# A change to a kernel

A Trainium2 kernel in Tile for eight cores. Each change is traced through the code before it is run; then its result is given, and at the end why.

## The inputs

From the reference program:

~~~python
kernel_name = 'mk_xattn_seq_d1_seqx_r4_f74cc1'
~~~

The reference program's inputs, by name, type and shape, before any split over the cores:

~~~text
x: bfloat16 [128, 128, 256]
ctx_1024: bfloat16 [128, 128, 256]
mask_BxSxS2_fk0: bfloat16 [128, 128, 128]
L0_xattn_Wq: bfloat16 [256, 256]
L0_xattn_bq: bfloat16 [256]
L0_xattn_Wk: bfloat16 [256, 256]
L0_xattn_bk: bfloat16 [256]
L0_xattn_Wv: bfloat16 [256, 256]
L0_xattn_bv: bfloat16 [256]
L0_xattn_Wo: bfloat16 [256, 256]
L0_xattn_bo: bfloat16 [256]
L0_xattn_Wg: bfloat16 [256, 256]
L0_xattn_bg: bfloat16 [256]
L0_xattn_W1: bfloat16 [1024, 256]
L0_xattn_b1: bfloat16 [1024]
L0_xattn_W2: bfloat16 [256, 1024]
L0_xattn_b2: bfloat16 [256]
L0_xattn_g1: bfloat16 [256]
L0_xattn_be1: bfloat16 [256]
L0_xattn_g2: bfloat16 [256]
L0_xattn_be2: bfloat16 [256]
~~~

## The kernel

This version passes the check below. Parts that the changes do not touch are left out, as marked.

~~~python
import numpy as np
import ml_dtypes
import concourse.bass as bass
import concourse.tile as tile
from concourse import mybir
from concourse.libnrt import PhysicalAddress
from concourse.replica_groups import get_dma_mask_from_physical, logical_to_physical_core_id
BF = mybir.dt.bfloat16
F32 = mybir.dt.float32
ALU = mybir.AluOpType
ACTF = mybir.ActivationFunctionType
N_CORES = 8
NB = 16
GB = 4
NG = NB // GB
S = 128
D = 256
H = 16
# ... lines 19 to 24 left out
def _tables():
    p = np.arange(128)
    ident = np.eye(128, dtype=np.float32)
# ... lines 28 to 32 left out
    tb = np.concatenate([ident, sel.reshape(128, 512), i32], axis=1).astype(ml_dtypes.bfloat16)
    even = ((p // 16) % 2 == 0).astype(np.float32)
    tf = np.stack([even, 1 - even], axis=1).astype(np.float32)
    return tb, tf
class Task:
    __slots__ = ("eng", "dur", "emit", "deps", "prio", "acq", "ready", "start", "end", "done", "own")
    def __init__(self, eng, dur, emit, deps, prio, acq):
        self.eng, self.dur, self.emit, self.deps, self.prio, self.acq = eng, dur, emit, deps, prio, acq
        self.ready = self.start = self.end = None
        self.done, self.own = False, None
class Plan:
    LAT = 0.13
    def __init__(self, bufs):
        self.tasks, self.bufs = [], bufs
        self.hold = {}
        self.rel = {}
    def add(self, eng, dur, emit, deps=(), prio=0.0, acq=()):
        engs = {eng: dur} if isinstance(eng, str) else dict(eng)
        t = Task(engs, dur, emit, [d for d in deps if d is not None], prio, acq)
        self.tasks.append(t)
        return t
    def release(self, buf, key, tasks):
        self.rel.setdefault((buf, key), []).extend(tasks)
    def run(self):
        free = {}
        todo = list(self.tasks)
        opened = {b: [] for b in self.bufs}
        while todo:
            cands = []
            for t in todo:
                if not all(d.done for d in t.deps):
                    continue
                r, ok = 0.0, True
                for b, key in t.acq:
                    if len(opened[b]) >= self.bufs[b]:
                        old = self.rel[(b, opened[b][-self.bufs[b]])]
                        if not all(q.done for q in old):
                            ok = False
                            break
                        r = max([r] + [q.end + self.LAT for q in old])
                if not ok:
                    continue
                for e, du in t.eng.items():
                    rr = r
                    for d in t.deps:
                        rr = max(rr, d.end + (0.0 if d.own == e and e == "PE" else self.LAT))
                    cands.append((max(rr, free.get(e, 0.0)), e, du, t))
            assert cands, "plan is stuck"
            best = {}
            for c in cands:
                e = c[1]
                if e not in best or c[0] < best[e]:
                    best[e] = c[0]
            e = min(best, key=lambda k: best[k])
            lim = best[e] + TOL.get(e, 0.0)
            pick = min((c for c in cands if c[1] == e and c[0] <= lim), key=lambda c: (c[3].prio, c[0]))
            s, e, du, t = pick
            if len(t.eng) > 1:
                alt = min((c for c in cands if c[3] is t), key=lambda c: c[0] + c[2])
                s, e, du, t = alt
            t.start, t.end, t.done, t.own = s, s + du, True, e
            free[e] = t.end
            for b, key in t.acq:
                opened[b].append(key)
            todo.remove(t)
            t.emit(e) if t.emit else None
TOL = {"PE": 0.15, "A": 0.2, "D": 0.2, "P": 0.1}
PIECES = {g: [[0, 1, 2, 3]] for g in range(NG)}
PIECES[NG - 1] = [[0, 1], [2], [3]]
def kernel(tc, ins, outs):
    nc = tc.nc
    out = outs[0]
    x, ctx, mask = ins["x"], ins["ctx_1024"], ins["mask_BxSxS2_fk0"]
    W = {k[len("L0_xattn_"):]: v for k, v in ins.items() if k.startswith("L0_xattn_")}
    tb, tf = _tables()
    tb_d = nc.inline_tensor(tb, name="tbl_b")
    tf_d = nc.inline_tensor(tf, name="tbl_f")
    ENG = {"A": nc.scalar, "D": nc.vector, "P": nc.gpsimd}
    AD, MU = ALU.add, ALU.mult
    from contextlib import ExitStack
    with ExitStack() as es:
        cp = es.enter_context(tc.tile_pool(name="const", bufs=1))
        io = es.enter_context(tc.tile_pool(name="io", bufs=1))
        wk = es.enter_context(tc.tile_pool(name="work", bufs=2))
        ps = es.enter_context(tc.tile_pool(name="psum", bufs=1, space=bass.MemoryType.PSUM))
        xt = [io.tile([128, GB, D], BF, name=f"x{g}") for g in range(NG)]
        ct = [io.tile([128, GB, D], BF, name=f"c{g}") for g in range(NG)]
        mR = [io.tile([128, GB, 4, S], BF, name=f"mr{g}") for g in range(NG)]
        recv = [io.tile([128, N_CORES - 1, GB, D], BF, name=f"recv{g}") for g in range(NG)]
        cb = cp.tile([128, 672], BF, name="cb")
        cf = cp.tile([128, 2], F32, name="cf")
        ident = cb[:, 0:128]
        sel = cb[:, 128:640].rearrange("p (j t) -> p j t", j=4)
        i32 = cb[:, 640:672]
        wn = {n: cp.tile([128, 2, 256], BF, name="n" + n) for n in ["Wq", "Wk", "Wv", "Wo", "Wg"]}
        nW = cp.tile([128, 8 * 512], BF, name="nW")
        nW1 = nW[:, 0:2048].rearrange("p (o i) -> p o i", o=8)
        nW2 = nW[:, 2048:4096].rearrange("p (o i) -> p o i", o=2)
        hTt = [cp.tile([128, 8, 512], BF, name="hT0"), nW[:].rearrange("p (f s) -> p f s", f=8)]
        vsets = [[("bq", 2), ("bk", 2), ("g1", 2), ("be1", 2)], [("bv", 2), ("g2", 2), ("be2", 2), ("b1", 8)]]
        vrow = [cp.tile([32, 128], BF, name=f"vrow{i}") for i in range(2)]
        cols = [cp.tile([128, 16], F32, name=f"cols{i}") for i in range(2)]
        vof, nrow = {}, []
        for i, vs in enumerate(vsets):
            o = 0
            for nme, n in vs:
                vof[nme] = (i, o, n)
# ... lines 140 to 148 stand in the diff
            t = L[name] = Task({}, 0, None, [], 0, ())
            t.done, t.end, t.own = True, clock[0], "dma"
        def load_vec(nme, eng):
            i, o, n = vof[nme]
            load(nme, eng, vrow[i][o:o + n, :], W[nme][:].rearrange("(r c) -> r c", c=128), 0.05)
        def load_w(nme, eng):
            load(nme, eng, wn[nme][:], W[nme][:, :].rearrange("(o p) i -> p o i", p=128), 0.4)
        def load_x(g, eng):
            load(f"x{g}", eng, xt[g][:], x[g * GB:(g + 1) * GB].rearrange("b s d -> s b d"), 0.8)
        def load_c(g, eng):
            load(f"c{g}", eng, ct[g][:], ctx[g * GB:(g + 1) * GB].rearrange("b s d -> s b d"), 0.8)
        def load_m(g, eng):
            for r in range(4):
# ... lines 162 to 169 stand in the diff
        load("cf", sy, cf[:], tf_d[:, :], 0.05)
        load_w("Wk", sc)
        load_m(0, sy)
        load_w("Wv", sy)
        load_w("Wo", sy)
        for n, _ in vsets[1]:
            load_vec(n, sy)
        load_w("Wg", sy)
        load_c(0, sy)
        for i, nme in enumerate(["bo", "bg", "b2"]):
            load(nme, sy, bcast[:, i, :], W[nme][:].partition_broadcast(128), 0.2)
        load_x(1, sy)
        load_m(1, sy)
        load_c(1, sy)
        load("W1", sy, nW1, W["W1"][:, :].rearrange("(o p) i -> p o i", p=128), 1.5)
        load("W2", sy, nW2, W["W2"][:, :].rearrange("(o p) i -> p o i", p=128), 1.5)
        for g in range(2, NG):
            load_x(g, sy)
            load_m(g, sy)
            load_c(g, sy)
        mhalf = cp.tile([128, GB], F32, name="mhalf")
        nc.gpsimd.memset(mhalf[:], -0.5)
        NM = 2
        nmt = [cp.tile([128, 4, 32], BF, name=f"nm{i}") for i in range(NM)]
        vt = [cp.tile([128, GB, H, 17], BF, name=f"v{i}") for i in range(2)]
        for t in nmt:
            nc.gpsimd.memset(t[:], 0.0)
        for t in vt:
            nc.gpsimd.memset(t[:, :, :, 16:17], 1.0)
        c1 = cp.tile([128, 256], F32, name="c1")
        b2f = cp.tile([128, 256], F32, name="b2f")
        bq4 = cp.tile([128, 2], F32, name="bq4")
        bvb = cp.tile([128, 2, 128], BF, name="bvb")
        wT = {n: cp.tile([128, 2, 256], BF, name="T" + n) for n in wn}
        w1T = cp.tile([128, 2, 1024], BF, name="w1T")
        w2T = cp.tile([128, 8, 256], BF, name="w2T")
        def col(nme, c):
            i, o, _ = vof[nme]
            return cols[i][:, o + c:o + c + 1]
        def mmt(dt=F32):
            return ps.tile([128, 512 if dt == F32 else 1024], dt, name="mm" if dt == F32 else "mmb", tag="mm", bufs=2)
        def copy(e, o_, i_):
            if e == "A":
                nc.scalar.copy(out=o_, in_=i_)
            else:
                ENG[e].tensor_copy(out=o_, in_=i_)
        def affine(e, o_, i_, scale, bias):
            if e == "A":
                nc.scalar.activation(out=o_, in_=i_, func=ACTF.Identity, scale=scale, bias=bias)
            else:
                ENG[e].tensor_scalar(out=o_, in0=i_, scalar1=scale, scalar2=bias, op0=MU, op1=AD)
        uid = [0]
        def unit(pe_dur, pe, evacs, deps, prio, buf="mm", dt=F32):
            uid[0] += 1
            key, box = uid[0], {}
            def em(e):
                if buf == "mm":
                    box["t"] = mmt(dt)
                elif buf == "tr":
                    box["t"] = ps.tile([128, 1024], BF, name="tr")
# ... lines 230 to 243 stand in the diff
            _, ev = unit(0.1, pe, [({"D": 0.1}, lambda e, t, i=i: copy(e, cols[i][:, 0:nrow[i]], t[:, 0:nrow[i]]), ())],
                         [L["cb"]] + [L[n] for n, _ in vsets[i]], -20 + i, buf="tr")
            T["cols", i] = ev[0]
        T["bq4"] = add("D", 0.1, lambda e: nc.vector.tensor_scalar(out=bq4[:], in0=cols[0][:, 0:2], scalar1=0.25,
                                                                   scalar2=None, op0=MU), [T["cols", 0]], -19)
        for pr, n in enumerate(["Wq", "Wk", "Wv", "Wo", "Wg"]):
            def pe(t, n=n):
                v = t[:, 0:512].rearrange("p (d o) -> p d o", d=2)
                for oc in range(2):
                    for dc in range(2):
                        nc.tensor.transpose(v[:, dc, oc * 128:(oc + 1) * 128],
                                            wn[n][:, oc, dc * 128:(dc + 1) * 128], ident)
            _, ev = unit(0.35, pe, [({"A": 0.48, "D": 0.35},
                                     lambda e, t, n=n: copy(e, wT[n][:].rearrange("p d o -> p (d o)"), t[:, 0:512]), ())],
                         [L["cb"], L[n]], -18 + pr if pr < 3 else -2 + pr * 0.1, dt=BF)
            T[n] = ev[0]
        def bv_cols(e):
            for c in range(2):
                nc.vector.tensor_copy(out=bvb[:, c, :], in_=col("bv", c).to_broadcast([128, 128]))
        t = add("D", 0.3, bv_cols, [T["cols", 1]], -1.5)
        def pe_c1(t):
            for c in range(2):
                nc.tensor.matmul(t[:, 0:256], lhsT=bvb[:, c, :], rhs=wT["Wo"][:, c, :], start=(c == 0), stop=(c == 1))
        def ev_c1(e, t):
            nc.vector.tensor_tensor(out=c1[:], in0=t[:, 0:256], in1=bcast[:, 0, :], op=AD)
            nc.vector.tensor_tensor(out=c1[:], in0=c1[:], in1=bcast[:, 1, :], op=AD)
        _, ev = unit(0.27, pe_c1, [({"D": 0.8}, ev_c1, [L["bo"], L["bg"]])], [t, T["Wo"]], -1.4)
        T["c1"] = ev[0]
        T["b2f"] = add("P", 0.4, lambda e: nc.gpsimd.tensor_copy(out=b2f[:], in_=bcast[:, 2, :]), [L["b2"]], 1.0)
        T["w1"], T["w2"] = [], []
        for dc in range(2):
            def pe(t, dc=dc):
                for oc in range(8):
                    nc.tensor.transpose(t[:, oc * 128:(oc + 1) * 128], nW1[:, oc, dc * 128:(dc + 1) * 128], ident)
            _, ev = unit(0.55, pe, [({"A": 0.9, "D": 0.6}, lambda e, t, dc=dc: copy(e, w1T[:, dc, :], t[:]), ())],
                         [L["W1"]], 4.2 + dc * 0.3, dt=BF)
            T["w1"].append(ev[0])
        for hf in range(2):
            def pe(t, hf=hf):
                v = t[:].rearrange("p (f o) -> p f o", f=4)
                for f in range(4):
                    for oc in range(2):
                        nc.tensor.transpose(v[:, f, oc * 128:(oc + 1) * 128],
                                            nW2[:, oc, (hf * 4 + f) * 128:(hf * 4 + f + 1) * 128], ident)
            _, ev = unit(0.55, pe, [({"A": 0.9, "D": 0.6},
                                     lambda e, t, hf=hf: copy(e, w2T[:, hf * 4:(hf + 1) * 4, :].rearrange("p f o -> p (f o)"), t[:]), ())],
                         [L["W2"]], 5.0 + hf * 0.3, dt=BF)
            T["w2"].append(ev[0])
        tiles = {}
        def ln_stats(src, mv):
            bs = wk.tile([128, 6], F32, name="bs", bufs=4)
            nc.vector.bn_stats(out=bs[:], in_=src)
            nc.vector.bn_aggr(out=mv, in_=bs[:])
        def ln_rstd(mv, rn, nb):
            g_ = nc.gpsimd
            g_.tensor_scalar(out=rn[:, :, 0], in0=mv[:, :, 1], scalar1=1.0, scalar2=EPS, op0=MU, op1=AD)
            g_.tensor_tensor(out=rn[:, :, 0], in0=rn[:, :, 0], in1=mhalf[:, 0:nb], op=ALU.pow)
            for b in range(nb):
                g_.tensor_scalar(out=rn[:, b, 1:2], in0=mv[:, b, 0:1], scalar1=rn[:, b, 0:1], scalar2=-1.0, op0=MU, op1=MU)
        def get(name, g, shape, dt, bufs=2):
            k = (name, g)
            if k not in tiles:
# ... lines 306 to 407 stand in the diff
            tok = slice(b * S, (b + 1) * S)
            prio = float(n)
            ch = -50.0 + n
            def s_tiles():
                return [ps.tile([128, 4, 128], F32, name=f"s{r}") for r in range(4)]
            def p1(e):
                sp = cur["s1", n] = s_tiles()
                for r in range(4):
                    for j in range(4):
                        nc.tensor.matmul(sp[r][32 * j:32 * j + 32, :, :], lhsT=i32[RG[r], :],
                                         rhs=mR[g][RG[r], b, j, :].unsqueeze(1).to_broadcast([32, 4, 128]),
                                         start=True, stop=False, skip_group_check=True)
                for j in range(4):
                    c, q = j // 2, j % 2
# ... lines 422 to 428 stand in the diff
                    if r == 0:
                        cur["mx", n] = wk.tile([128, 4, 4], F32, name="mx")
                    nc.vector.tensor_reduce(out=cur["mx", n][:, r, :], in_=cur["s1", n][r][:], axis=mybir.AxisListType.X,
                                            op=ALU.max, negate=True)
                mxs.append(add("D", 0.6, em, [t1] + mxs[-1:], ch))
            plan.release("s", (1, n), mxs)
            def nm_(e):
                nm, mx = nmt[n % NM], cur["mx", n]
                nc.vector.tensor_copy(out=nm[:, :, 0:4], in_=mx[:])
                nc.vector.tensor_tensor(out=nm[:, :, 4:8], in0=mx[:], in1=nm[:, :, 0:4], op=ALU.subtract)
            tn = add("D", 0.32, nm_, mxs, ch - 1)
            def p2a(e):
                sp = cur["s2", n] = s_tiles()
                for j in range(4):
                    for r in range(4):
                        nc.tensor.matmul(sp[r][:, :, 32 * j:32 * j + 32], lhsT=mR[g][RG[r], b, j, :],
                                         rhs=i32[RG[r], :].unsqueeze(1).to_broadcast([32, 4, 32]),
                                         start=(j == 0), stop=False, skip_group_check=True)
                for j in range(4):
                    c, q = j // 2, j % 2
                    for r in range(4):
                        nc.tensor.matmul(sp[r][:, j, :], lhsT=tiles["kT", g][RG[r], c, tok],
                                         rhs=tiles["qT", g][RG[r], c, q, tok], start=False, stop=False, skip_group_check=True)
            t2 = add("PE", 0.7, p2a, mxs, ch - 1, [("s", (2, n))])
            T["p2a", n] = t2
            def ev_m(e, t):
                mT = cur["mT", n] = wk.tile([128, 128], BF, name="mT")
                copy(e, mT[:], t[:, 0:128])
            _, ev = unit(0.1, lambda t: nc.tensor.transpose(t[:, 0:128], nmt[n % NM][:].rearrange("p r k -> p (r k)"), ident),
                         [({"A": 0.16, "D": 0.14}, ev_m, ())], [tn], ch - 1.5, buf="tr")
            def p2b(e):
                sp = cur["s2", n]
                for j in range(4):
                    for r in range(4):
                        pr = slice(32 * r, 32 * r + 8)
                        nc.tensor.matmul(sp[r][:, j, :], lhsT=sel[pr, j, :], rhs=cur["mT", n][pr, :],
                                         start=False, stop=True, skip_group_check=True)
            t3 = add("PE", 0.35, p2b, [t2, ev[0]], ch - 1)
            es_ = []
            for r in range(4):
                def em(e, r=r):
                    if r == 0:
                        cur["P", n] = wk.tile([128, 4, 4, 128], BF, name="P")
                    nc.scalar.activation(out=cur["P", n][:, r], in_=cur["s2", n][r][:], func=ACTF.Exp)
                es_.append(add("A", 0.48, em, [t3, T.get(("pv", n - 2))] + es_[-1:], ch - 1))
            plan.release("s", (2, n), es_)
            def pv(t):
                P = cur["P", n]
                pvv = t[:, 0:272].rearrange("p (h k) -> p h k", k=17)
                for r in range(4):
                    for j in range(4):
                        h = (j // 2) * 8 + r * 2 + (j % 2)
                        nc.tensor.matmul(pvv[:, h, :], lhsT=P[:, r, j, :], rhs=vt[g % 2][:, b, h, :], start=True, stop=True)
            def norm(e, t):
                pvv = t[:, 0:272].rearrange("p (h k) -> p h k", k=17)
                rc = wk.tile([128, H], F32, name="rc")
# ... lines 485 to 491 stand in the diff
                ohf = cur["oh", n][:].rearrange("p h k -> p (h k)")
                for c in range(2):
                    nc.tensor.transpose(t[:, c * 128:(c + 1) * 128], ohf[:, c * 128:(c + 1) * 128], ident)
            def ev_o(e, t):
                oT = cur["oT", n] = wk.tile([128, 2, 128], BF, name="oT")
                copy(e, oT[:].rearrange("p c s -> p (c s)"), t[:, 0:256])
            p, ev = unit(0.15, ot, [({"A": 0.27, "D": 0.2}, ev_o, [T.get(("o", n - 2))])], [ev[0]], prio + 0.6, buf="tr")
            T["ot", n] = p
            def o_(t):
                for c in range(2):
                    nc.tensor.matmul(t[:, 0:256], lhsT=tiles["cT", g][:, c, tok], rhs=wT["Wg"][:, c, :], start=(c == 0), stop=False)
                for c in range(2):
                    nc.tensor.matmul(t[:, 0:256], lhsT=cur["oT", n][:, c, :], rhs=wT["Wo"][:, c, :], start=False, stop=(c == 1))
# ... lines 505 to 511 stand in the diff
                cur["mv2", n] = wk.tile([128, 1, 2], F32, name="mv2")
                ln_stats(tiles["tg", g][:, b, :], cur["mv2", n][:, 0, :])
            s2 = add("D", 0.55, st2, ev, prio + 1.2)
            def rs2(e):
                cur["rn2", n] = wk.tile([128, 1, 2], F32, name="rn2")
                ln_rstd(cur["mv2", n], cur["rn2", n], 1)
            r2 = add("P", 1.0, rs2, [s2], prio + 1.2)
            def xh2(e):
                rn = cur["rn2", n]
                affine(e, get("xh2", g, [128, GB, D], BF)[:, b, :], tiles["tg", g][:, b, :], rn[:, 0, 0:1], rn[:, 0, 1:2])
            T["xh2", n] = add({"D": 0.25}, 0, xh2, [r2] + T.get(("x2pe", g - 2), []), prio + 1.4)
            T["tb", n] = add("P", 0.7, lambda e: nc.gpsimd.tensor_tensor(out=tiles["tg", g][:, b, :], in0=tiles["tg", g][:, b, :],
                                                                         in1=b2f[:], op=AD), [T["xh2", n], T["b2f"]], prio + 1.6)
        def stage_c(g, bs):
            nb, b0 = len(bs), bs[0]
            base = 4 * (g + 1)
            last = g == NG - 1
            cs = slice(b0 * S, (b0 + nb) * S)
            W_ = nb * S
            def pe_x(t):
                v = t[:, 0:2 * W_].rearrange("p (c b s) -> p c b s", c=2, b=nb)
# ... lines 533 to 543 stand in the diff
            relu = []
            for f0 in range(0, 8, fpb):
                def pe(t, f0=f0):
                    for i in range(fpb):
# ... lines 548 to 564 stand in the diff
            ys = []
            for b in bs:
                def pe(t, b=b):
                    for f in range(8):
                        nc.tensor.matmul(t[:, 0:256], lhsT=hTt[g % 2][:, f, b * S:(b + 1) * S],
# ... lines 570 to 576 stand in the diff
            add("P", 0.5, lambda e: send(g, b0, nb), ys, base + 5)
        npiece = sum(len(v) for v in PIECES.values())
        with tc.collective(replica_groups=[list(range(N_CORES))], shared_outs=[r[:] for r in recv], sems=npiece) as cc:
            sent = [0]
            def send(g, b, nb):
                sem = cc.sems[sent[0]]
                sent[0] += 1
                mine, got = ct[g][:, b:b + nb], recv[g][:, :, b:b + nb]
                lo = g * GB + b
                nc.sync.dma_start(out=out[lo:lo + nb].rearrange("b s d -> s b d"), in_=mine)
                for arm in tc.SwitchCoreId([mybir.EngineType.Pool, mybir.EngineType.SP], n=512):
                    rank = arm.logical % N_CORES
                    base = arm.logical - rank
                    phys = lambda r: logical_to_physical_core_id(base + r, arm.node_id_4)
                    dst = PhysicalAddress.from_phys(phys(0))
                    if rank:
                        cc.remote_dma(got[:, rank - 1], mine, remote_sem=sem, pid=dst.pnc, routing_id=dst.rid,
                                      dma_engine_mask=get_dma_mask_from_physical(phys(rank), phys(0)))
                    else:
# ... lines 596 to 613 stand in the diff
~~~

## The check

Each version is built for the chip and then run in the instruction-level simulator with its race detector on. The run must end, and the outputs must be finite and agree with the reference within bounds. A version can fail by a data race, a semaphore race, a deadlock, NaN or inf, wrong values, a read of memory that it has not written, or a refusal by the build. The simulator fills memory that was never written with NaN and refuses most reads of bytes that still belong to an earlier tile. Tile gives a tile its slot at its first write; tiles of one tag take their slots in the order in which the code first writes them, while other ready work may be reordered; a deadlock over slots is found when the kernel is built.

## Change 1, to the kernel above

~~~diff
--- before.py
+++ after.py
@@ -140,9 +140,10 @@
                 o += n
             nrow.append(o)
         bcast = cp.tile([128, 3, 256], BF, name="bcast")
-        plan = Plan({"mm": 2, "tr": 1, "po": 1, "s": 1})
+        plan = Plan({"qf": 2, "mm": 2, "tr": 1, "po": 1, "s": 1})
         add = plan.add
         L, clock = {}, [2.4]
+        T = {}
         def load(name, eng, dst, src, cost):
             eng.dma_start(out=dst, in_=src)
             clock[0] += cost
@@ -162,8 +163,11 @@
                 load(f"m{g}", eng, mR[g][32 * r:32 * r + 32],
                      mask[g * GB:(g + 1) * GB].rearrange("b (j i) t -> i b j t", i=32), 0.75)
         sy, sc = nc.sync, nc.scalar
-        load_x(0, sy)
-        load("cb", sc, cb[:], tb_d[:, :], 0.5)
+        for b in range(2):
+            load("x0", sy, xt[0][:, 2 * b:2 * b + 2, :], x[2 * b:2 * b + 2].rearrange("b s d -> s b d"), 0.4)
+            if b == 0:
+                load("cb", sc, cb[:], tb_d[:, :], 0.5)
+                T_x0a = L["x0"]
         for n, _ in vsets[0]:
             load_vec(n, sy)
         load_w("Wq", sc)
@@ -230,14 +234,13 @@
                 else:
                     box["t"] = ps.tile([128, 512], F32, name="po")
                 pe(box["t"])
-            p = add("PE", pe_dur, em, deps, prio, [(buf, key)])
+            p = add("PE", pe_dur, em, list(deps) + [d for v in evacs for d in v[2]], prio, [(buf, key)])
             ev = []
-            for engs, fn, dx in evacs:
+            for engs, fn, dx, *ax in evacs:
                 ev.append(add(engs, None if isinstance(engs, str) else 0, (lambda e, fn=fn: fn(e, box["t"])),
-                              [p] + list(dx), prio))
+                              [p] + list(dx), prio, ax[0] if ax else ()))
             plan.release(buf, key, ev)
             return p, ev
-        T = {}
         for i in range(2):
             def pe(t, i=i):
                 nc.tensor.transpose(t[:, 0:nrow[i]], vrow[i][0:nrow[i], :], ident[0:nrow[i], 0:nrow[i]])
@@ -306,102 +309,123 @@
                 tiles[k] = wk.tile(shape, dt, name=name, bufs=bufs)
             return tiles[k]
         RG = [slice(32 * r, 32 * r + 32) for r in range(4)]
-        def stage_a(g):
+        def stage_a(g, bs):
+            nb, b0 = len(bs), bs[0]
             base = 4 * (g - 1)
             first = g == 0
-            lnp = -17 if first else base + 0.5
+            W_ = nb * S
+            cs = slice(b0 * S, (b0 + nb) * S)
+            lnp = -80 + 10 * b0 if first else base + 0.5
             st_, xh_ = [], []
-            old = T.get(("xTpe", g - 2))
-            for b in range(GB):
+            old = T.get(("xTpe", g - 2), [])
+            def stats(e):
+                mv = tiles["mv1", g, b0] = wk.tile([128, GB, 2], F32, name="mv1", bufs=4)
+                for i in range(nb):
+                    ln_stats(xt[g][:, b0 + i, :], mv[:, i, :])
+            st_ = [add("D", 0.5 * nb, stats, [T_x0a if first and b0 < 2 else L[f"x{g}"]], lnp)]
+            def em(e):
+                rn = tiles["rn1", g, b0] = wk.tile([128, GB, 2], F32, name="rn1", bufs=4)
+                ln_rstd(tiles["mv1", g, b0][:, 0:nb], rn[:, 0:nb], nb)
+            rs = add("P", 0.6 + 0.4 * nb, em, st_, lnp + 0.1)
+            def xh(e):
+                rn = tiles["rn1", g, b0]
+                for i in range(nb):
+                    affine(e, get("xh1", g, [128, GB, D], BF)[:, b0 + i, :], xt[g][:, b0 + i, :], rn[:, i, 0:1], rn[:, i, 1:2])
+            xh_.append(add("D", 0.26 * nb, xh, [rs] + old, lnp + 0.2))
+            for b in bs:
                 def em(e, b=b):
-                    mv = get("mv1", g, [128, GB, 2], F32)
-                    ln_stats(xt[g][:, b, :], mv[:, b, :])
-                st_.append(add("D", 0.55, em, [L[f"x{g}"]], lnp + 0.01 * b))
-            def em(e):
-                ln_rstd(get("mv1", g, [128, GB, 2], F32), get("rn1", g, [128, GB, 2], F32), GB)
-            rs = add("P", 1.9, em, st_, lnp + 0.1)
-            for b in range(GB):
-                def em(e, b=b):
-                    rn = tiles["rn1", g]
-                    affine(e, get("xh1", g, [128, GB, D], BF)[:, b, :], xt[g][:, b, :], rn[:, b, 0:1], rn[:, b, 1:2])
-                xh_.append(add({"D": 0.2} if first or True else {"P": 0.55}, 0, em, [rs, old], lnp + 0.1))
-            mk = []
-            for b in range(GB):
-                def em(e, b=b):
-                    ENG[e].tensor_scalar(out=mR[g][:, b], in0=mR[g][:, b], scalar1=1.0, scalar2=-1.0, op0=MU, op1=AD)
-                mk.append(add({"D": 0.25} if first else {"P": 0.5}, 0, em, [L[f"m{g}"]],
-                              (-5 if first else base + 1.5) + 0.01 * b))
-            T["mk", g] = mk
+                    if e == "A":
+                        nc.scalar.activation(out=mR[g][:, b], in_=mR[g][:, b], func=ACTF.Copy, scale=1.0, bias=-1.0)
+                    else:
+                        ENG[e].tensor_scalar(out=mR[g][:, b], in0=mR[g][:, b], scalar1=1.0, scalar2=-1.0, op0=MU, op1=AD)
+                T["mk", g, b] = add({"D": 0.25} if first and b == 0 else {"A": 0.55, "D": 0.25, "P": 0.6}, 0, em, [L[f"m{g}"]],
+                                    -75 if first and b == 0 else base + 2 + b)
             def pe_x(t):
-                v = t[:].rearrange("p (c b s) -> p c b s", c=2, b=GB)
-                for c in range(2):
-                    for b in range(GB):
-                        nc.tensor.transpose(v[:, c, b, :], tiles["xh1", g][:, b, c * 128:(c + 1) * 128], ident)
-            def ev_x(c):
-                return lambda e, t: affine(e, get("xT1", g, [128, 2, GB * S], BF)[:, c, :], t[:, c * 512:(c + 1) * 512],
-                                           col("g1", c), col("be1", c))
-            pr = (lambda i: -10 + i) if first else (lambda i: base + 2.0 + 0.3 * i)
+                v = t[:, 0:2 * W_].rearrange("p (c b s) -> p c b s", c=2, b=nb)
+                for c in range(2):
+                    for i in range(nb):
+                        nc.tensor.transpose(v[:, c, i, :], tiles["xh1", g][:, b0 + i, c * 128:(c + 1) * 128], ident)
+            def ev_x(e, t):
+                for c in range(2):
+                    affine(e, get("xT1", g, [128, 2, GB * S], BF)[:, c, cs], t[:, c * W_:(c + 1) * W_], col("g1", c), col("be1", c))
+            pr = (lambda i: lnp + 0.3 + 0.01 * i) if first else (lambda i: base + 2.0 + 0.3 * i)
             rel = T.get(("proj", g - 2), [])
-            p, xe = unit(0.6, pe_x, [({"A": 0.67, "D": 0.4}, ev_x(c), [T["cols", 0]] + rel) for c in range(2)],
+            p, xe = unit(0.15 * nb, pe_x, [({"A": 0.31 * nb + 0.2, "D": 0.21 * nb + 0.1}, ev_x, [T["cols", 0]] + rel)],
                          xh_ + [L["cb"]], pr(0), dt=BF)
-            T["xTpe", g] = p
-            proj = []
+            T.setdefault(("xTpe", g), []).append(p)
+            proj = T.setdefault(("proj", g), [])
             lastp2 = T.get(("p2a", 4 * (g - 2) + 3))
-            qk = []
-            def mm_proj(wname, c):
-                def pe(t):
-                    for dc in range(2):
-                        nc.tensor.matmul(t[:], lhsT=wT[wname][:, dc, c * 128:(c + 1) * 128],
-                                         rhs=tiles["xT1", g][:, dc, :], start=(dc == 0), stop=(dc == 1))
-                return pe
-            for c in range(2):
-                def ev_q(e, t, c=c):
-                    qf = tiles["qf", g, c] = wk.tile([128, 512], BF, name="qf")
-                    affine(e, qf[:], t[:], 0.25, bq4[:, c:c + 1])
-                p, ev = unit(0.55, mm_proj("Wq", c), [({"A": 0.57, "D": 0.62}, ev_q, [T["bq4"]])],
-                             xe + [T["Wq"]], pr(1 + 2 * c))
+            qk = T["qk", g, b0] = []
+            jobs = [(w, c) for c in range(2) for w in ("Wq", "Wk")]
+            per = min(4, 4 // nb)
+            for u in range(0, 4, per):
+                js = jobs[u:u + per]
+                def pe(t, js=js):
+                    for i, (w, c) in enumerate(js):
+                        for dc in range(2):
+                            nc.tensor.matmul(t[:, i * W_:(i + 1) * W_], lhsT=wT[w][:, dc, c * 128:(c + 1) * 128],
+                                             rhs=tiles["xT1", g][:, dc, cs], start=(dc == 0), stop=(dc == 1))
+                qs = [c for w, c in js if w == "Wq"]
+                key = ("qf", g, b0, u)
+                def ev(e, t, js=js, qs=qs, key=key):
+                    if qs:
+                        tiles[key] = wk.tile([128, 512], BF, name="qf", bufs=2)
+                    for i, (w, c) in enumerate(js):
+                        if w == "Wq":
+                            k = qs.index(c)
+                            affine(e, tiles[key][:, k * W_:(k + 1) * W_], t[:, i * W_:(i + 1) * W_], 0.25, bq4[:, c:c + 1])
+                        else:
+                            affine(e, get("kT", g, [128, 2, GB * S], BF)[:, c, cs], t[:, i * W_:(i + 1) * W_], 1.0, col("bk", c))
+                kdep = [lastp2] if any(w == "Wk" for w, _ in js) else []
+                n_ = len(js)
+                p, e_ = unit(0.14 * nb * n_, pe, [({"A": (0.106 * nb + 0.14) * n_, "D": (0.133 * nb + 0.08) * n_}, ev,
+                                                   [T["bq4"]] + kdep, [("qf", key)] if qs else [])],
+                             xe + [T[w] for w, _ in js], pr(1 + u))
                 proj.append(p)
-                for q in range(2):
-                    def em(e, c=c, q=q):
-                        nc.vector.tensor_scalar(out=get("qT", g, [128, 2, 2, GB * S], BF)[:, c, q, :],
-                                                in0=tiles["qf", g, c][:], scalar1=cf[:, q:q + 1], scalar2=None, op0=MU)
-                    qk.append(add("D", 0.22, em, [ev[0], lastp2, L["cf"]], pr(1 + 2 * c)))
-                def ev_k(e, t, c=c):
-                    affine(e, get("kT", g, [128, 2, GB * S], BF)[:, c, :], t[:], 1.0, col("bk", c))
-                p, ev = unit(0.55, mm_proj("Wk", c), [({"A": 0.57, "D": 0.62}, ev_k, [lastp2])],
-                             xe + [T["Wk"]], pr(2 + 2 * c))
-                proj.append(p)
-                qk += ev
-            vv = []
-            for bp in range(2):
-                def pe(t, bp=bp):
-                    for i in range(2):
-                        b = bp * 2 + i
+                qk += e_
+                if qs:
+                    def msk(e, qs=qs, key=key):
+                        for k, c in enumerate(qs):
+                            for q in range(2):
+                                nc.vector.tensor_scalar(out=get("qT", g, [128, 2, 2, GB * S], BF)[:, c, q, cs],
+                                                        in0=tiles[key][:, k * W_:(k + 1) * W_], scalar1=cf[:, q:q + 1],
+                                                        scalar2=None, op0=MU)
+                    qk.append(add("D", (0.13 + 0.07 * nb) * len(qs) * 2, msk, [e_[0], lastp2, L["cf"]], pr(1 + u)))
+                    plan.release("qf", key, [qk[-1]])
+            for i0 in range(0, nb, 2):
+                m = min(2, nb - i0)
+                def pe(t, i0=i0, m=m):
+                    for i in range(m):
+                        b = b0 + i0 + i
                         for dc in range(2):
                             nc.tensor.matmul(t[:, i * 256:(i + 1) * 256], lhsT=tiles["xT1", g][:, dc, b * S:(b + 1) * S],
                                              rhs=wT["Wv"][:, dc, :], start=(dc == 0), stop=(dc == 1))
-                def ev_v(e, t, bp=bp):
-                    copy(e, vt[g % 2][:, bp * 2:bp * 2 + 2, :, 0:16], t[:].rearrange("p (b h d) -> p b h d", b=2, h=H))
-                p, ev = unit(0.6, pe, [({"A": 0.48, "D": 0.62}, ev_v, [T.get(("pv", 4 * (g - 2) + 3))])],
-                             xe + [T["Wv"]], pr(5 + bp))
+                def ev_v(e, t, i0=i0, m=m):
+                    b = b0 + i0
+                    copy(e, vt[g % 2][:, b:b + m, :, 0:16], t[:, 0:256 * m].rearrange("p (b h d) -> p b h d", b=m, h=H))
+                p, e_ = unit(0.3 * m, pe, [({"A": 0.22 * m + 0.1, "D": 0.27 * m + 0.08}, ev_v, [T.get(("pv", 4 * (g - 2) + 3))])],
+                             xe + [T["Wv"]], (0.2 + b0 if first else pr(5 + i0 // 2)))
                 proj.append(p)
-                vv += [ev[0]] * 2
-            T["proj", g] = proj
-            T["qk", g], T["vv", g] = qk, vv
+                for i in range(m):
+                    T["vv", g, b0 + i0 + i] = e_[0]
+            for b in bs:
+                T["qk", g, b] = qk
+                T["mk", g] = T.get(("mk", g), [])
             def pe_c(t):
-                v = t[:].rearrange("p (c b s) -> p c b s", c=2, b=GB)
-                for c in range(2):
-                    for b in range(GB):
-                        nc.tensor.transpose(v[:, c, b, :], ct[g][:, b, c * 128:(c + 1) * 128], ident)
-            _, ev = unit(0.6, pe_c, [({"A": 0.9, "D": 0.6},
-                                      lambda e, t: copy(e, get("cT", g, [128, 2, GB * S], BF)[:].rearrange("p c s -> p (c s)"), t[:]),
-                                      [T.get(("o", 4 * (g - 2) + 3))])],
-                         [L[f"c{g}"], L["cb"]], pr(7), dt=BF)
-            T["cT", g] = ev[0]
-            for b in range(GB):
+                v = t[:, 0:2 * W_].rearrange("p (c b s) -> p c b s", c=2, b=nb)
+                for c in range(2):
+                    for i in range(nb):
+                        nc.tensor.transpose(v[:, c, i, :], ct[g][:, b0 + i, c * 128:(c + 1) * 128], ident)
+            def ev_c(e, t):
+                copy(e, get("cT", g, [128, 2, GB * S], BF)[:, :, cs], t[:, 0:2 * W_].rearrange("p (c s) -> p c s", c=2))
+            _, ev = unit(0.15 * nb, pe_c, [({"A": 0.22 * nb + 0.1, "D": 0.15 * nb + 0.1}, ev_c, [T.get(("o", 4 * (g - 2) + 3))])],
+                         [L[f"c{g}"], L["cb"]], (0.4 + b0 if first else pr(7)), dt=BF)
+            for b in bs:
+                T["cT", g, b] = ev[0]
+            for b in bs:
                 def em(e, b=b):
                     nc.gpsimd.tensor_tensor(out=get("tg", g, [128, GB, D], F32, 3)[:, b, :], in0=xt[g][:, b, :], in1=c1[:], op=AD)
-                T["xc", g, b] = add("P", 0.55, em, [T["c1"], L[f"x{g}"]] + T.get(("y", g - 3), []), 4 * g - 0.5 + b)
+                T["xc", g, b] = add("P", 0.65, em, [T["c1"], L[f"x{g}"]] + T.get(("y", g - 3), []), 4 * g - 0.5 + b)
         cur = {}
         def stage_b(n):
             g, b = divmod(n, GB)
@@ -422,7 +446,7 @@
                     for r in range(4):
                         nc.tensor.matmul(sp[r][:, j, :], lhsT=tiles["qT", g][RG[r], c, q, tok],
                                          rhs=tiles["kT", g][RG[r], c, tok], start=False, stop=True, skip_group_check=True)
-            t1 = add("PE", 0.85, p1, T["qk", g] + [T["mk", g][b]], ch, [("s", (1, n))])
+            t1 = add("PE", 0.85, p1, T["qk", g, b] + [T["mk", g, b]], ch, [("s", (1, n))])
             mxs = []
             for r in range(4):
                 def em(e, r=r):
@@ -485,7 +509,7 @@
                 nc.vector.reciprocal(out=rc[:], in_=pvv[:, :, 16])
                 oh = cur["oh", n] = wk.tile([128, H, 16], BF, name="oh")
                 nc.vector.tensor_tensor(out=oh[:], in0=pvv[:, :, 0:16], in1=rc[:].unsqueeze(2).to_broadcast([128, H, 16]), op=MU)
-            p, ev = unit(0.55, pv, [({"D": 0.6}, norm, [T.get(("ot", n - 2))])], es_ + [T["vv", g][b // 2 * 2 + b % 2 if False else b]],
+            p, ev = unit(0.55, pv, [({"D": 0.6}, norm, [T.get(("ot", n - 2))])], es_ + [T["vv", g, b]],
                          prio + 0.6, buf="po")
             T["pv", n] = p
             def ot(t):
@@ -505,7 +529,7 @@
             def ev_t(e, t):
                 tg = tiles["tg", g]
                 nc.vector.tensor_tensor(out=tg[:, b, :], in0=t[:, 0:256], in1=tg[:, b, :], op=AD)
-            p, ev = unit(0.55, o_, [({"D": 0.35}, ev_t, [T["xc", g, b]])], [ev[0], T["cT", g], T["Wo"], T["Wg"]],
+            p, ev = unit(0.55, o_, [({"D": 0.35}, ev_t, [T["xc", g, b]])], [ev[0], T["cT", g, b], T["Wo"], T["Wg"]],
                          prio + 0.8, buf="po")
             T["o", n] = p
             def st2(e):
@@ -533,11 +557,11 @@
                 for c in range(2):
                     for i in range(nb):
                         nc.tensor.transpose(v[:, c, i, :], tiles["xh2", g][:, b0 + i, c * 128:(c + 1) * 128], ident)
-            def ev_x(c):
-                return lambda e, t: affine(e, get("x2T", g, [128, 2, GB * S], BF)[:, c, cs], t[:, c * W_:(c + 1) * W_],
-                                           col("g2", c), col("be2", c))
-            p, xe = unit(0.15 * nb, pe_x, [({"A": 0.67 * nb / 4 + 0.1, "D": 0.4 * nb / 4 + 0.1}, ev_x(c),
-                                            [T["cols", 1]] + T.get(("f", g - 2), [])) for c in range(2)],
+            def ev_x(e, t):
+                for c in range(2):
+                    affine(e, get("x2T", g, [128, 2, GB * S], BF)[:, c, cs], t[:, c * W_:(c + 1) * W_], col("g2", c), col("be2", c))
+            p, xe = unit(0.15 * nb, pe_x, [({"A": 0.31 * nb + 0.2, "D": 0.21 * nb + 0.1}, ev_x,
+                                            [T["cols", 1]] + T.get(("f", g - 2), []))],
                          [T["xh2", 4 * g + q] for q in bs], base + 2.0, dt=BF)
             T.setdefault(("x2pe", g), []).append(p)
             fpb = min(8, 512 // W_)
@@ -548,17 +572,16 @@
                         for dc in range(2):
                             nc.tensor.matmul(t[:, i * W_:(i + 1) * W_], lhsT=w1T[:, dc, (f0 + i) * 128:(f0 + i + 1) * 128],
                                              rhs=tiles["x2T", g][:, dc, cs], start=(dc == 0), stop=(dc == 1))
-                def ev(i, f0=f0):
-                    def fn(e, t):
+                def ev(e, t, f0=f0):
+                    for i in range(fpb):
                         f = f0 + i
                         o_, i_ = hTt[g % 2][:, f, cs], t[:, i * W_:(i + 1) * W_]
                         if e == "A":
                             nc.scalar.activation(out=o_, in_=i_, func=ACTF.Relu, bias=col("b1", f), scale=1.0)
                         else:
                             nc.vector.tensor_scalar(out=o_, in0=i_, scalar1=col("b1", f), scalar2=0.0, op0=AD, op1=ALU.max)
-                    return fn
-                p, ev_ = unit(0.58, pe, [({"A": W_ / 1200 + 0.15, "D": W_ / 960 + 0.1}, ev(i), T.get(("ff2", g - 2), []))
-                                         for i in range(fpb)],
+                p, ev_ = unit(0.58, pe, [({"A": (W_ / 1200 + 0.15) * fpb, "D": (W_ / 960 + 0.1) * fpb}, ev,
+                                          T.get(("ff2", g - 2), []))],
                               xe + T["w1"] + (T["w2"] if g == 1 else []), base + 2.3 + 0.3 * f0)
                 T.setdefault(("f", g), []).append(p)
                 relu += ev_
@@ -570,7 +593,7 @@
                                          rhs=w2T[:, f, :], start=(f == 0), stop=(f == 7))
                 def ev_y(e, t, b=b):
                     nc.vector.tensor_tensor(out=ct[g][:, b, :], in0=t[:, 0:256], in1=tiles["tg", g][:, b, :], op=AD)
-                p, ev = unit(1.1, pe, [({"D": 0.35}, ev_y, [T["tb", 4 * g + b], T["cT", g]])], relu + T["w2"], base + 4.8 + 0.5 * b)
+                p, ev = unit(1.1, pe, [({"D": 0.35}, ev_y, [T["tb", 4 * g + b], T["cT", g, b]])], relu + T["w2"], base + 4.8 + 0.5 * b)
                 T.setdefault(("ff2", g), []).append(p)
                 ys += ev
             T.setdefault(("y", g), []).extend(ys)
@@ -596,18 +619,18 @@
                         n = sum(bin(get_dma_mask_from_physical(phys(r), phys(0))).count("1") for r in range(1, N_CORES))
                         cc.wait_entry_barrier(synchronizes=[got])
                         cc.wait_inc(sem, n, acquire=[got])
-                        for r in range(1, N_CORES):
-                            nc.sync.dma_start(out=out[r * NB + lo:r * NB + lo + nb].rearrange("b s d -> s b d"),
-                                              in_=got[:, r - 1])
+                        far = out[NB:].rearrange("(r n) s d -> s r n d", n=NB)
+                        for i in range(nb):
+                            nc.sync.dma_start(out=far[:, :, lo + i], in_=got[:, :, i])
             ET = mybir.EngineType
-            with tc.manual_schedule(engines={ET.PE, ET.DVE, ET.Activation, ET.Pool}):
-                stage_a(0)
+            with tc.manual_schedule(engines={ET.PE, ET.DVE, ET.Activation, ET.Pool, ET.SP}):
+                for bs in ([0], [1], [2, 3]):
+                    stage_a(0, bs)
                 for g in range(NG):
                     if g + 1 < NG:
-                        stage_a(g + 1)
+                        stage_a(g + 1, [0, 1, 2, 3])
                     for b in range(GB):
                         stage_b(g * GB + b)
                     for bs in PIECES[g]:
                         stage_c(g, bs)
                 plan.run()
-                PLANDUMP = plan
~~~

### Trace

1. Hunks in order.
- Plan gains a "qf" resource of 2; `T = {}` moves up before `load`.
- The x0 load becomes two DMAs over halves of `xt[0]`; `T_x0a` keeps the first one's task.
- `unit`: the PE task also takes the evacuations' dependencies, and an evacuation may carry acquisitions.
- `stage_a(g, bs)` works on pieces. Tags touched are bs, mv1, rn1 (4 bufs), xh1, xT1, qf, kT, qT, cT, tg, and PSUM tag mm. ScalarE may now do the mask affine.
- `stage_b` and `stage_c` use keys per image; evacuations in `stage_c` are merged.
- `send` on rank 0 uses one DMA per image over 7 ranks; SP joins the manual schedule; group 0 is staged as [0], [1], [2,3].

2. Does every byte of `xt[0]` still arrive? Trip b=0 writes images 0:2 and trip b=1 writes 2:4, from x[0:2] and x[2:4]. Pieces [0] and [1] depend on `T_x0a` (b0 < 2) and piece [2,3] on the second `L["x0"]`. These are plan times only; Tile's tracking of the tile orders the real reads. `cb` is loaded once, under b == 0.

3. Can the new PE dependencies form a cycle in the plan? `list(deps) + [d for v in evacs for d in v[2]]` names only tasks built before that unit, and `add` drops None, so `kdep = [None]` for g < 2 is harmless. The graph stays acyclic. A PE task now starts only when its evacuation's named dependencies are done, so it holds mm, tr or po for less time than before.

4. One evacuation can still hold an mm slot while it waits: the one acquiring qf. For nb=4, `per` is 1, so the jobs are Wq0, Wk0, Wq1, Wk1 and the group takes two qf keys. Each is released by `msk`, which needs `lastp2`, that is p2a of image 4(g-2)+3.
Suppose both qf slots belong to group g and await that p2a, while two Wq units of g+1 fill mm. Group g+1's xT1 needs `proj` of g-1, which includes all of its v matmuls; xT1 of g likewise needed the v matmuls of g-2. The v evacuations have no qf acquisition and their other dependencies already passed with the PE task, so they drain.
The road to that p2a then runs through s, tr and po, and through mm for cT of earlier groups. Image 4(g-2)+3 reaches back, through es on pv(n-2), norm on ot(n-2) and ot on o(n-2), to `o` of image 4(g-3), hence to cT of g-3. That unit becomes ready once `c{g-3}` is loaded and o of g-5 is done, far ahead of x of g+1 in the load order, except that c0 and c1 follow x1 only by a few loads. A stuck plan is therefore not shown by the lines; it is a residual risk, with the assertion `"plan is stuck"` as its form.

5. Do real slots agree with the plan? qf: the tile is first written in `ev`, the same task that acquires the key, and last read in `msk`, which releases it. Emission is plan order, so the third qf is written only after the first's `msk`.
mv1 and rn1: six tiles on 4 slots (three for group 0, then g=1, 2, 3). The fifth, g=2, reuses the slot of piece [0], whose last readers, `rs` and `xh`, have priority near -80 and need only the first x load; x2 follows W1 and W2 in the loads. The order holds.
xh1: `old` is the list `xTpe` of g-2, with all three pieces for g=0. xT1: `rel` is the whole `proj` list of g-2, already complete when stage_a(2) is built. kT and qT for g=2 wait on `lastp2` in the units that write them.

6. Shapes. nb=1: W_=128, per=4, four jobs at columns 0, 128, 256, 384 of a 512-column fp32 bank; qs=[0,1], so qf columns 0:128 and 128:256 are written and read. nb=2: W_=256, per=2, in each of two units two jobs at 0 and 256, qs=[0] in the first and [1] in the second, one qf of 256 columns each. nb=4: one job of 512. `msk` reads exactly `k * W_:(k + 1) * W_`, all written by `ev`, and no unwritten qf column is touched. For kT and qT, `cs` is 0:128, 128:256, 256:512, which covers the group before `stage_b` reads `tok`. The v units write `vt` for b:b+m with m = 1, 1, 2, and column 16 keeps its memset 1.0.

7. PSUM accumulation: several start=True groups share a bank in the job loop. Each group runs its two dc matmuls before the next begins, on disjoint columns. The Trainium skill's PSUM page says `first_mm` clears bits and not data, over the bank, and harms only a group still open. None is open, and the evacuation follows as a tracked read. No tag or bank is added, so the count stays 2 + 1 + 1 + 4 = 8.

8. Names: T["qk", g, b], T["mk", g, b], T["vv", g, b] and T["cT", g, b] are set for every b in bs before `stage_b` is called, since stage_a(0, ·) three times and stage_a(g+1) come first. Closures bind js, qs, key, i0 and m by default arguments; b0, W_ and cs belong to one call. `ln_rstd` gets slices of nb columns, and reads of `mv[:, i, :]` stay within those written by `stats`.

9. Mask on ScalarE: `func=ACTF.Copy, scale=1.0, bias=-1.0`, in place on bf16 in SBUF. The Trainium skill's ScalarE page gives func(scale*in + bias), with immediates allowed, so 1 becomes 0 and 0 becomes -1, as on the other engines. Whether the builder treats Copy's float bias specially is not printed; nothing shown refuses it. `p1` of image b waits for the mask write of that b by the tracked tile. The Pool and VectorE variants read SBUF only.

10. Merged evacuations: x2T writes both c; relu runs i from 0 to fpb-1 with f = f0+i, as the separate tasks did. The `ff2` dependency is kept.

11. Output on rank 0: `far` starts at row NB, so far[:, r, lo+i] is row (r+1)*16+lo+i, and `got[:, r, i]` holds rank r+1's piece, matching the old `r * NB + lo` with `r - 1`. Both sides are [128, 7, 256]. With `out` 128 rows, the 112 remaining divide by 16. The reads follow `cc.wait_inc(sem, n, acquire=[got])`, whose semaphore is one per piece: 1+1+1+3 = 6 sends, `npiece` = 6.

12. SP in manual order: all loads are issued before the collective. In each send SP stores `mine`, then rank 0 waits for that piece. Later SP work is only later sends; no compute waits on it, and other ranks' sends do not need rank 0's completion in the printed lines. No ring of waits appears. The rest of the arm after those lines is unprinted only where the diff shows it, and it closes here.

13. Weighing: no wrong value, unwritten read or missing order was found. The riskiest new access is the second-to-fourth reuse of qf from an evacuation that holds mm; `plan.release("qf", key, [qk[-1]])` closes the reuse. The remaining doubts are a stuck plan or slot cycle, and the builder's view of Copy with a float bias. The forecast is a pass.

Verdict before the run: it passes the check (chance of passing: 79 in 100).

### Result

The version passed the check.

## Why change 1 passed

A near version deadlocked:

~~~text
concourse.bass_interp.DeadlockException: Deadlock detected!
Tile qf_298 (needed by I-299, InstTensorScalarPtr from kernel.py::224) is waiting for a slot of tag 'qf' (without tag= or offset=, a tile's tag is its name) of pool 'work' (bufs=3); all of that tag's slots are held by qf_285, qf_289, qf_295.
Tile mm_334 (needed by I-335, InstMatmult from kernel.py::366) is waiting for a slot of tag 'mm' (without tag= or offset=, a tile's tag is its name) of pool 'psum' (bufs=2); all of that tag's slots are held by mm_276, mm_323.
If the tiles on a line above must be live at the same time, raise bufs= for their tag or give some of them another tag.
[cut]
~~~

From that version to this one (the hunks that bear on the fault; one other is left out):

~~~diff
--- before.py
+++ after.py
@@ -141,5 +141,5 @@
             nrow.append(o)
         bcast = cp.tile([128, 3, 256], BF, name="bcast")
-        plan = Plan({"mm": 2, "tr": 1, "po": 1, "s": 1})
+        plan = Plan({"qf": 2, "mm": 2, "tr": 1, "po": 1, "s": 1})
         add = plan.add
         L, clock = {}, [2.4]
@@ -235,9 +235,9 @@
                     box["t"] = ps.tile([128, 512], F32, name="po")
                 pe(box["t"])
-            p = add("PE", pe_dur, em, deps, prio, [(buf, key)])
+            p = add("PE", pe_dur, em, list(deps) + [d for v in evacs for d in v[2]], prio, [(buf, key)])
             ev = []
-            for engs, fn, dx in evacs:
+            for engs, fn, dx, *ax in evacs:
                 ev.append(add(engs, None if isinstance(engs, str) else 0, (lambda e, fn=fn: fn(e, box["t"])),
-                              [p] + list(dx), prio))
+                              [p] + list(dx), prio, ax[0] if ax else ()))
             plan.release(buf, key, ev)
             return p, ev
@@ -366,9 +366,13 @@
                             nc.tensor.matmul(t[:, i * W_:(i + 1) * W_], lhsT=wT[w][:, dc, c * 128:(c + 1) * 128],
                                              rhs=tiles["xT1", g][:, dc, cs], start=(dc == 0), stop=(dc == 1))
-                def ev(e, t, js=js):
+                qs = [c for w, c in js if w == "Wq"]
+                key = ("qf", g, b0, u)
+                def ev(e, t, js=js, qs=qs, key=key):
+                    if qs:
+                        tiles[key] = wk.tile([128, 512], BF, name="qf", bufs=2)
                     for i, (w, c) in enumerate(js):
                         if w == "Wq":
-                            qf = tiles["qf", g, b0, c] = wk.tile([128, 512], BF, name="qf", bufs=3)
-                            affine(e, qf[:, 0:W_], t[:, i * W_:(i + 1) * W_], 0.25, bq4[:, c:c + 1])
+                            k = qs.index(c)
+                            affine(e, tiles[key][:, k * W_:(k + 1) * W_], t[:, i * W_:(i + 1) * W_], 0.25, bq4[:, c:c + 1])
                         else:
                             affine(e, get("kT", g, [128, 2, GB * S], BF)[:, c, cs], t[:, i * W_:(i + 1) * W_], 1.0, col("bk", c))
@@ -376,16 +380,17 @@
                 n_ = len(js)
                 p, e_ = unit(0.14 * nb * n_, pe, [({"A": (0.106 * nb + 0.14) * n_, "D": (0.133 * nb + 0.08) * n_}, ev,
-                                                   [T["bq4"]] + kdep)],
+                                                   [T["bq4"]] + kdep, [("qf", key)] if qs else [])],
                              xe + [T[w] for w, _ in js], pr(1 + u))
                 proj.append(p)
                 qk += e_
-                for w, c in js:
-                    if w != "Wq":
-                        continue
-                    def msk(e, c=c):
-                        for q in range(2):
-                            nc.vector.tensor_scalar(out=get("qT", g, [128, 2, 2, GB * S], BF)[:, c, q, cs],
-                                                    in0=tiles["qf", g, b0, c][:, 0:W_], scalar1=cf[:, q:q + 1], scalar2=None, op0=MU)
-                    qk.append(add("D", 0.2 + 0.07 * nb, msk, [e_[0], lastp2, L["cf"]], pr(1 + u)))
+                if qs:
+                    def msk(e, qs=qs, key=key):
+                        for k, c in enumerate(qs):
+                            for q in range(2):
+                                nc.vector.tensor_scalar(out=get("qT", g, [128, 2, 2, GB * S], BF)[:, c, q, cs],
+                                                        in0=tiles[key][:, k * W_:(k + 1) * W_], scalar1=cf[:, q:q + 1],
+                                                        scalar2=None, op0=MU)
+                    qk.append(add("D", (0.13 + 0.07 * nb) * len(qs) * 2, msk, [e_[0], lastp2, L["cf"]], pr(1 + u)))
+                    plan.release("qf", key, [qk[-1]])
             for i0 in range(0, nb, 2):
                 m = min(2, nb - i0)
~~~

The place most likely to break is the staging tag qf. `ev` first writes a qf tile while it drains an mm bank, and `msk`, which frees that tile, also waits for `lastp2`, the p2a of image 4(g-2)+3.

The near version shows the break. Its plan was `Plan({"mm": 2, "tr": 1, "po": 1, "s": 1})`, with no qf, so the planned order could place a fourth qf write before an earlier qf's `msk`. The message fits that: qf_298 waits while qf_285, qf_289 and qf_295 hold all three slots, and mm_334 waits behind mm_276 and mm_323. That qf_298's writer drains one of those mm tiles is likely; the message does not name the pair.

In this version `"qf": 2` equals `bufs=2`. The evacuation acquires `("qf", key)`, and `plan.release("qf", key, [qk[-1]])` lets `run` emit a third qf write only after the first tile's `msk` is emitted. Besides, `list(deps) + [d for v in evacs for d in v[2]]` keeps a PE task from opening an mm bank before its evacuation's named dependencies are done, and `ev` now takes one qf tile per evacuation where the near version took one per Wq job. Which of these edits alone would suffice is not run.

The rule is slot order at first write, given in the check's text; the message shows the resulting wait. A deadlock found while building gives no program, so no chip is involved.

The trace in hindsight. Step 5 decided it: acquire in `ev`, release after `msk`, and equal counts in plan and pool.

Step 4's chain holds as a formula: the p2a of image n waits for s, hence for es of n-1, pv of n-3, ot of n-5 and `o` of n-7, which is image 4(g-3) for n = 4(g-2)+3. But `NG` is 4, so its case, which needs a `lastp2` and a group g+1, arises only for g = 2, where that image number is negative and the chain names no `o` and no cT. Step 4 is false where it says that c0 follows x1: `load_c(0, sy)` comes before `load_x(1, sy)`, and only c1 follows x1.

Step 12's "all loads are issued before the collective" agrees with the printed load calls. The arm is printed in full, its end in the diff. The wait that the step puts on rank 0 is not made by `cc.wait_inc`, which by default executes nothing and holds no engine; it is made by the later stores on `nc.sync`, because they read `got`.

The result settles the doubt about a stuck plan. It settles the one about Copy with bias -1.0, for build and simulator and not for the chip, only if the plan gave a mask task to ScalarE, which is not printed.

To carry over. When a hand-made plan fixes the engine order, check each multi-slot tag whose release waits on later work: it is enough that it is a resource in the plan, with the pool's slot count, acquired by the first writer and released by the last reader, or that its first writer depends in the plan on the last readers of the tile whose slot it takes.
